# A change to a kernel

A Trainium2 kernel in Tile for eight cores. Each change is traced through the code before it is run; then its result is given, and at the end why.

## The inputs

From the reference program:

~~~python
kernel_name = 'mk_prb_d1_jaxref_r8_367c42'
_drawn_inputs = setup_float32
def setup_float32(seed: int=0):
    np.random.seed(seed)
    _w = jnp.asarray
    def _L0_attn_setup():
        import jax, jax.numpy as jnp
        import numpy as np
        EMBED_DIM = 128
        NUM_HEADS = 16
        D_K = EMBED_DIM // NUM_HEADS
        B, T = (4, 256)
        key = jax.random.key(0)
        k_x, k_wqkv, k_wo = jax.random.split(key, 3)
        x = jax.random.normal(k_x, (B, T, EMBED_DIM), dtype=jnp.float32)
        std = np.sqrt(2.0 / EMBED_DIM).astype(np.float32)
        W_qkv = jax.random.normal(k_wqkv, (EMBED_DIM, 3 * EMBED_DIM), dtype=jnp.float32) * std
        b_qkv = jnp.zeros((3 * EMBED_DIM,), dtype=jnp.float32)
        W_o = jax.random.normal(k_wo, (EMBED_DIM, EMBED_DIM), dtype=jnp.float32) * std
        b_o = jnp.zeros((EMBED_DIM,), dtype=jnp.float32)
        return {'x': x, 'W_qkv': W_qkv, 'b_qkv': b_qkv, 'W_o': W_o, 'b_o': b_o}
    _L0_attn_in = _L0_attn_setup()
    def _L0_ffn_setup():
        import jax, jax.numpy as jnp
        import numpy as np
        B, S, D, F, E, K = (2, 256, 128, 256, 8, 2)
        key = jax.random.key(0)
        ks = jax.random.split(key, 5)
        scale = 0.02
        return {'x': jax.random.normal(ks[0], (B, S, D), dtype=jnp.float32), 'Wg': jax.random.normal(ks[1], (E, D), dtype=jnp.float32) * scale, 'W1': jax.random.normal(ks[2], (E, F, D), dtype=jnp.float32) * scale, 'W2': jax.random.normal(ks[3], (E, F, D), dtype=jnp.float32) * scale, 'W3': jax.random.normal(ks[4], (E, D, F), dtype=jnp.float32) * scale}
    _L0_ffn_in = _L0_ffn_setup()
    _d = {'L0_attn_x': _L0_attn_in['x'], 'L0_attn_W_qkv': _L0_attn_in['W_qkv'], 'L0_attn_b_qkv': _L0_attn_in['b_qkv'], 'L0_attn_W_o': _L0_attn_in['W_o'], 'L0_attn_b_o': _L0_attn_in['b_o'], 'L0_ffn_Wg': _L0_ffn_in['Wg'], 'L0_ffn_W1': _L0_ffn_in['W1'], 'L0_ffn_W2': _L0_ffn_in['W2'], 'L0_ffn_W3': _L0_ffn_in['W3']}
    _x0 = _d['L0_attn_x']
    _d['L0_attn_x'] = jax.random.normal(jax.random.fold_in(jax.random.key(0), 1), (4, 512, 128), dtype=_x0.dtype)
    del _x0
    return _d
def setup_float32(seed=0):
    import zlib
    import numpy as np
    out = dict(_drawn_inputs(seed))
    spreads = {'L0_attn_b_qkv': (0.0, 0.1), 'L0_attn_b_o': (0.0, 0.345)}
    factors = {'L0_ffn_Wg': 8.0, 'L0_ffn_W1': 8.0, 'L0_ffn_W2': 8.0, 'L0_ffn_W3': 8.0}
    for name, (base, spread) in spreads.items():
        noise = np.random.default_rng([zlib.crc32(name.encode()), seed]).standard_normal(out[name].shape)
        drawn = base * np.exp(spread * noise) if base else spread * noise
        out[name] = jnp.asarray(drawn.astype(out[name].dtype))
    for name, factor in factors.items():
        out[name] = (out[name] * factor).astype(out[name].dtype)
    return out
def setup_inputs():
    return {k: jnp.asarray(v).astype(jnp.bfloat16) for k, v in setup_float32(0).items()}
~~~

## The kernel

This version passes the check below.

~~~python
import ml_dtypes
import numpy as np
import concourse.bass as bass
from concourse import mybir
from concourse.kernels.custom_comms.operand import get_peer_info
from concourse.libnrt import ArmIdentity, TRN2_NUM_CORES_PER_NODE
BF = mybir.dt.bfloat16
F32 = mybir.dt.float32
I32 = mybir.dt.int32
ACT = mybir.ActivationFunctionType
ALU = mybir.AluOpType
AX = mybir.AxisListType
ENG = mybir.EngineType
T, D, H, DK, E, F = 512, 128, 16, 8, 8, 256
NEG = -1.0e30
SCALE = float(DK) ** -0.5
SUM_LO, SUM_HI = 1.0e-18, 1.0e18
N_ARMS = 4 * TRN2_NUM_CORES_PER_NODE
def input_shard_spec():
    return {
        "L0_attn_x": (("core_a", "core_b"), None, None),
    }
def _chip(arm):
    first = int(arm) // 8 * 8
    cores = [ArmIdentity(k, n=N_ARMS) for k in range(first, first + 8)]
    return [c.pa for c in sorted(cores, key=lambda c: c.logical % 8)]
def _engines(src, dst):
    return get_peer_info(src, dst).peer_dma_mask.bit_count()
def _constants():
    iota = np.tile(np.arange(8, dtype=np.float32), (128, 1))
    hmx = np.zeros((128, 8, 64), np.float32)
    hmx[np.arange(128), (np.arange(128) // DK) % 8, :] = 1.0
    k = np.arange(128)[:, None, None]
    p = np.arange(2)[None, :, None]
    i = np.arange(64)[None, None, :]
    keep = (k <= 2 * i + p).astype(np.float32).reshape(128, 128)
    q = np.arange(128)[:, None, None]
    k = np.arange(256)[None, None, :]
    tri = np.where(k > 2 * q + p, NEG, 0.0).astype(np.float32)
    cb = np.concatenate([keep, iota], axis=1)
    return cb, hmx, tri
def kernel(tc, ins, outs):
    nc = tc.nc
    x = ins["L0_attn_x"]
    wqkv, bqkv = ins["L0_attn_W_qkv"], ins["L0_attn_b_qkv"]
    wo, bo = ins["L0_attn_W_o"], ins["L0_attn_b_o"]
    wg, w1, w2, w3 = ins["L0_ffn_Wg"], ins["L0_ffn_W1"], ins["L0_ffn_W2"], ins["L0_ffn_W3"]
    out = outs[0]
    cb_np, hmx_np, tri_np = _constants()
    cb_d = nc.inline_tensor(cb_np.astype(ml_dtypes.bfloat16), name="const_cb")
    hmx_d = nc.inline_tensor(hmx_np.astype(ml_dtypes.bfloat16), name="const_hm")
    tri_d = nc.inline_tensor(tri_np.astype(ml_dtypes.bfloat16), name="const_tri")
    with (
        tc.sbuf_pool(name="sb", bufs=1) as sb,
        tc.psum_pool(name="ps", bufs=2) as ps,
        tc.psum_pool(name="ms", bufs=3) as ms,
        tc.psum_pool(name="ps1", bufs=1) as ps1,
        nc.allow_low_precision(reason="bf16 operands"),
    ):
        order = tc.manual_schedule(engines={ENG.PE, ENG.DVE, ENG.Activation, ENG.Pool})
        order.__enter__()
        x_sb = sb.tile([128, 4, D], BF, name="x_sb")
        wqkv_sb = sb.tile([128, 384], BF, name="wqkv_sb")
        hmx = sb.tile([128, 8, 64], BF, name="hmx")
        cbt = sb.tile([128, 136], BF, name="cbt")
        xq = sb.tile([128, 2, 2, D], BF, name="xq")
        w1T = sb.tile([128, 1, E * F], BF, name="w1T")
        w2T = sb.tile([128, 1, E * F], BF, name="w2T")
        w3T = sb.tile([128, 2, E * D], BF, name="w3T")
        wo_sb = sb.tile([128, D], BF, name="wo_sb")
        bo_sb = sb.tile([1, D], BF, name="bo_sb")
        tri = sb.tile([128, 2, 256], BF, name="tri")
        nc.sync.dma_start(out=x_sb[:, 0:2], in_=x[0, 0:256].rearrange("(j p) d -> p j d", p=128))
        nc.scalar.preload_act_table_set("natural_log_exp_and_others")
        nc.scalar.dma_start(out=wqkv_sb[:], in_=wqkv[:, :])
        nc.sync.dma_start(out=x_sb[:, 2:4], in_=x[0, 256:512].rearrange("(j p) d -> p j d", p=128))
        nc.sync.dma_start(out=hmx[:], in_=hmx_d[:, :, :])
        nc.sync.dma_start(out=cbt[:], in_=cb_d[:, :])
        nc.sync.dma_start_transpose(out=w1T[:], in_=w1.rearrange("e f d -> (e f) d"))
        nc.sync.dma_start_transpose(out=w2T[:], in_=w2.rearrange("e f d -> (e f) d"))
        nc.sync.dma_start_transpose(out=w3T[:], in_=w3.rearrange("e d f -> (e d) f"))
        nc.sync.dma_start(out=tri[:], in_=tri_d[:, :, :])
        iota = cbt[:, 128:136]
        keep2 = cbt[:, 0:128].rearrange("k (p i) -> k p i", p=2)
        ident = sb.tile([128, 128], BF, name="ident")
        center = sb.tile([128, 128], BF, name="center")
        nc.vector.memset(ident[:], 0.0)
        nc.gpsimd.affine_select(
            out=ident[:], in_=ident[:], compare_op=ALU.not_equal, fill=1.0, base=0, pattern=[[-1, 128]],
            channel_multiplier=1,
        )
        zero = sb.tile([128, 512], BF, name="zero")
        nc.vector.memset(zero[:], 0.0)
        eps = sb.tile([128, 1], F32, name="eps")
        nc.vector.memset(eps[:], 1e-5)
        ones = sb.tile([128, 128], BF, name="ones")
        nc.vector.memset(ones[:], 1.0)
        pid = nc.vector.partition_id()
        par = nc.vector.snap(pid % 2, min_val=0, max_val=1)
        bqv = sb.tile([128, 2], BF, name="bqv")
        nc.gpsimd.dma_start(out=bqv[:], in_=bqkv.rearrange("(s p) -> p s", s=3)[:, 0::2])
        wgT = sb.tile([128, 8], BF, name="wgT")
        nc.gpsimd.dma_start(out=wgT[:], in_=wg.rearrange("e d -> d e"))
        nc.gpsimd.dma_start(
            out=xq[:].rearrange("q a c d -> q a (c d)"), in_=x[0].rearrange("(a q c) d -> q a (c d)", a=2, c=2)
        )
        nc.gpsimd.dma_start(out=wo_sb[:], in_=wo[:, :])
        nc.gpsimd.dma_start(out=bo_sb[:], in_=bo[:].rearrange("(o d) -> o d", o=1))
        P = sb.tile([128, 4, H, 4, 64], BF, name="P")
        vaug = sb.tile([128, 4, H, DK + 1], BF, name="vaug")
        recv = [sb.tile([128, 4, 2, D], BF, name=f"recv{a}") for a in range(2)]
        bq = sb.tile([128, 1], F32, name="bq")
        bv = sb.tile([128, 128], BF, name="bv")
        KT = sb.tile([128, 512], BF, name="KT")
        selv = sb.tile([128, 64], BF, name="selv")
        nc.vector.tensor_copy(
            selv[:].unsqueeze(2), ident[:].rearrange("p (i c) -> p i c", c=2)[:, :, bass.ds(par, 1)]
        )
        nc.vector.tensor_scalar(center[:], ident[:], -1.0 / D, None, op0=ALU.add)
        nc.gpsimd.memset(vaug[:, :, :, DK : DK + 1], 1.0)
        nc.gpsimd.tensor_copy(bq[:], bqv[:, 0:1])
        nc.gpsimd.tensor_copy(bv[:], bqv[:, 1:2].to_broadcast([128, 128]))
        nc.gpsimd.memset(P[:, 1, :, 0, :].bitcast(F32), 0.0)
        bank = ps1.tile([128, 512], F32, name="bank")
        av = bank[:, 0:288].rearrange("p (a h d) -> p a h d", a=2, h=H)
        av0 = nc.tensor.matmul(
            bank[:], lhsT=zero[:, 0:128], rhs=zero[:], start=True, stop=False, skip_group_check=True,
        )
        def after(ins, first):
            tc.add_manual_dep(
                ins.ins, first.ins.name,
                mybir.DependencyInfo(mybir.DependencyClass.NoSync, mybir.DependencyReason.DATA),
                reason="psum group order",
            )
        def accumulate(dst, first, lhsT, rhs):
            m = nc.tensor.matmul(dst, lhsT=lhsT, rhs=rhs, start=False, stop=False, skip_group_check=True)
            after(m, first)
        def spin(n, w=224):
            for _ in range(n):
                accumulate(bank[:, 288 : 288 + w], av0, zero[:, 0:128], zero[:, 0:w])
        spin(7)
        st = sb.tile([128, 4, 6], F32, name="st")
        mv = sb.tile([128, 4, 2], F32, name="mv")
        lnv = sb.tile([128, 4], F32, name="lnv")
        rstd = sb.tile([128, 4], F32, name="rstd")
        rsb = sb.tile([128, 4], BF, name="rsb")
        def stats(a):
            for j in (2 * a, 2 * a + 1):
                nc.vector.bn_stats(st[:, j, :], x_sb[:, j, :])
            for j in (2 * a, 2 * a + 1):
                nc.vector.bn_aggr(mv[:, j, :], st[:, j, :])
        def inverse_std(a):
            two = slice(2 * a, 2 * a + 2)
            nc.scalar.activation(lnv[:, two], mv[:, two, 1], ACT.Ln, bias=eps[:])
            return two
        rT = sb.tile([128, 4, 128], BF, name="rT")
        xro = sb.tile([128, 2, 128], BF, name="xro")
        xoT = sb.tile([128, 2, 128], BF, name="xoT")
        rso = sb.tile([128, 2, 128], BF, name="rso")
        rsk = sb.tile([128, 4, 128], BF, name="rsk")
        wc = sb.tile([128, 384], BF, name="wc")
        wcq = ms.tile([128, 128], F32, name="wcq", tag="ms")
        rtp0 = ms.tile([128, 2, 128], BF, name="rtp0", tag="ms")
        rbp0 = ms.tile([128, 128], F32, name="rbp0", tag="ms")
        wck = ps.tile([128, 256], F32, name="wck", tag="sc")
        k0 = ps.tile([128, 256], F32, name="k0", tag="sc")
        def flip_x(a, dst):
            for f in range(2):
                nc.tensor.transpose(dst[:, f, :], x_sb[:, 2 * a + f, :], ident[:])
        def mine(dst, src):
            nc.vector.tensor_copy(
                dst.rearrange("p (f i) -> p f i", f=2).unsqueeze(3),
                src.rearrange("p f (i c) -> p f i c", c=2)[:, :, :, bass.ds(par, 1)],
            )
        qT = sb.tile([128, 256], BF, name="qT")
        QE = sb.tile([128, 8, 4, 64], BF, name="QE")
        def scale_q(a, q, r):
            dst = qT[:, 128 * a : 128 * a + 128]
            nc.vector.tensor_tensor(dst, q, r, op=ALU.mult)
        def bias_q(a):
            dst = qT[:, 128 * a : 128 * a + 128]
            nc.vector.tensor_scalar(dst, dst, bq[:], SCALE, op0=ALU.add, op1=ALU.mult)
        def expand_q(t, eng=nc.vector):
            eng.tensor_tensor(
                QE[:, :, t, :], qT[:, 64 * t : 64 * t + 64].unsqueeze(1).to_broadcast([128, 8, 64]), hmx[:],
                op=ALU.mult,
            )
        keep = sb.tile([128, 64], BF, name="keep")
        def scores(j, t, between=None):
            scale = rstd[:, j : j + 1] if t < 2 else 1.0
            s = ps.tile([128, 2, 8, 64], F32, name="s", tag="sc")
            for r in range(2):
                rows = slice(64 * r, 64 * r + 64)
                nc.tensor.matmul(
                    s[:, r, :, :], lhsT=KT[rows, 128 * j : 128 * j + 128], rhs=QE[rows, :, t, :],
                    start=True, stop=True,
                )
            if between is not None:
                between()
            nc.scalar.activation(
                P[:, j, :, t, :], s[:].rearrange("p r h i -> p (r h) i"), ACT.Exp, scale=scale
            )
        def mask(j, eng=nc.vector):
            eng.tensor_tensor(
                P[:, j, :, j, :], P[:, j, :, j, :], keep[:].unsqueeze(1).to_broadcast([128, H, 64]), op=ALU.mult
            )
        def attend(a, j):
            for h in range(H):
                accumulate(
                    av[:, a, h, :], av0, P[:, j, h, 2 * a : 2 * a + 2, :].rearrange("p t i -> p (t i)"),
                    vaug[:, j, h, :],
                )
        rcp = sb.tile([128, 2, H], F32, name="rcp")
        at = sb.tile([128, 2, H, DK], BF, name="at")
        fine = sb.tile([128, 2, 2, H], F32, name="fine")
        good = sb.tile([128, 2, H], BF, name="good")
        def normalize():
            nc.vector.reciprocal(rcp[:], av[:, :, :, DK])
            nc.vector.tensor_tensor(
                at[:], av[:, :, :, 0:DK], rcp[:].unsqueeze(3).to_broadcast([128, 2, H, DK]), op=ALU.mult
            )
        atT = sb.tile([128, 2, 128], BF, name="atT")
        def turn(copy):
            for a in range(2):
                nc.tensor.transpose(fin[:, a, :], at[:, a, :, :].rearrange("p h d -> p (h d)"), ident[:])
            copy(atT[:], fin[:])
        xoc = sb.tile([128, 2, D], F32, name="xoc")
        def residual():
            t = ms.tile([128, D], F32, name="cst", tag="ms")
            nc.tensor.matmul(t[:], lhsT=ones[0:1, :], rhs=bo_sb[:], start=True, stop=False)
            nc.tensor.matmul(t[:], lhsT=bv[:], rhs=wo_sb[:], start=False, stop=True)
            yield
            nc.vector.tensor_tensor(
                xoc[:].unsqueeze(2), t[:].unsqueeze(1).unsqueeze(1).to_broadcast([128, 2, 1, D]),
                xq[:, :, bass.ds(par, 1), :], op=ALU.add,
            )
        def project(a):
            accumulate(accs[a], starts[a], atT[:, a, :], wo_sb[:])
        wgc = sb.tile([128, 2, 8], BF, name="wgc")
        gate = sb.tile([128, 2, 8], BF, name="gate")
        rsn = sb.tile([128, 2], F32, name="rsn")
        m8 = sb.tile([128, 2, 8], F32, name="m8")
        i8 = sb.tile([128, 2, 8], mybir.dt.uint32, name="i8")
        i8f = sb.tile([128, 2, 2], F32, name="i8f")
        dm = sb.tile([128, 2], F32, name="dm")
        e2 = sb.tile([128, 2], F32, name="e2")
        pr = sb.tile([128, 2, 2], F32, name="pr")
        pick = sb.tile([128, 2, 2, 8], F32, name="pick")
        rslo = sb.tile([128, 4], BF, name="rslo")
        def gating_scores():
            gps = ms.tile([128, 3, 8], F32, name="gps", tag="ms")
            for a in range(2):
                for k in range(2):
                    nc.tensor.matmul(gps[:, a, :], lhsT=xro[:, a, :], rhs=wgc[:, k, :], start=k == 0, stop=k == 1)
                for f in range(2):
                    for k, part in enumerate((rsb, rslo)):
                        nc.tensor.matmul(
                            gps[64 * f : 64 * f + 64, 2, a : a + 1], lhsT=selv[:],
                            rhs=part[:, 2 * a + f : 2 * a + f + 1], start=k == 0, stop=k == 1,
                        )
            return gps
        def gating_steps(gps):
            for a in range(2):
                nc.vector.max(m8[:, a, :], gps[:, a, :])
            nc.vector.tensor_copy(rsn[:], gps[:, 2, 0:2])
            yield
            nc.vector.tensor_tensor(dm[:], m8[:, :, 1], m8[:, :, 0], op=ALU.subtract)
            for a in range(2):
                nc.vector.max_index(i8[:, a, :], m8[:, a, :], gps[:, a, :])
            yield
            nc.vector.tensor_tensor(dm[:], dm[:], rsn[:], op=ALU.mult)
            nc.vector.tensor_copy(i8f[:], i8[:, :, 0:2])
            yield
        def gating_exp():
            nc.scalar.activation(e2[:], dm[:], ACT.Exp)
        def weight_steps():
            nc.vector.tensor_scalar(pr[:, :, 0], e2[:], 1.0, None, op0=ALU.add)
            nc.vector.tensor_tensor(
                pick[:], iota.unsqueeze(1).unsqueeze(1).to_broadcast([128, 2, 2, 8]),
                i8f[:].unsqueeze(3).to_broadcast([128, 2, 2, 8]), op=ALU.is_equal,
            )
            yield
            nc.vector.reciprocal(pr[:, :, 0], pr[:, :, 0])
            yield
            nc.vector.tensor_tensor(pr[:, :, 1], pr[:, :, 0], e2[:], op=ALU.mult)
            yield
            nc.vector.tensor_tensor(pick[:], pick[:], pr[:].unsqueeze(3).to_broadcast([128, 2, 2, 8]), op=ALU.mult)
            yield
            nc.vector.tensor_tensor(gate[:], pick[:, :, 0, :], pick[:, :, 1, :], op=ALU.add)
        xe = sb.tile([128, E, 2, 128], BF, name="xe")
        def gate_x(half):
            gb = ms.tile([128, 4, 2, 128], BF, name="gb", tag="ms")
            for n in range(4):
                for a in range(2):
                    e = 4 * half + n
                    nc.tensor.transpose(gb[:, n, a, :], gate[:, a, e : e + 1].to_broadcast([128, 128]), ident[:])
            nc.vector.tensor_tensor(
                xe[:, 4 * half : 4 * half + 4, :, :], gb[:], xoT[:].unsqueeze(1).to_broadcast([128, 4, 2, 128]),
                op=ALU.mult,
            )
        def exp_std(dst, two):
            nc.scalar.activation(dst[:, two], lnv[:, two], ACT.Exp, scale=-0.5)
        def spread_keys(a, t):
            for f in range(2):
                j = 2 * a + f
                nc.tensor.transpose(t[:, f, :], rsb[:, j : j + 1].to_broadcast([128, 128]), ident[:])
        stats(0)
        flip_x(0, rtp0)
        spin(1)
        nc.tensor.matmul(wcq[:], lhsT=center[:], rhs=wqkv_sb[:, 0:128], start=True, stop=True)
        nc.tensor.matmul(wck[:], lhsT=center[:], rhs=wqkv_sb[:, 128:384], start=True, stop=True)
        nc.scalar.copy(rT[:, 0:2, :], rtp0[:])
        two = inverse_std(0)
        exp_std(rsb, two)
        nc.scalar.copy(wc[:, 128:384], wck[:])
        nc.vector.tensor_copy(wc[:, 0:128], wcq[:])
        mine(xro[:, 0, :], rT[:, 0:2, :])
        spin(1)
        rtp1 = ms.tile([128, 2, 128], BF, name="rtp1", tag="ms")
        flip_x(1, rtp1)
        q0 = ms.tile([128, 128], F32, name="q0", tag="ms")
        nc.tensor.matmul(q0[:], lhsT=wc[:, 0:128], rhs=xro[:, 0, :], start=True, stop=True)
        for f in range(2):
            nc.tensor.matmul(
                rbp0[:, 64 * f : 64 * f + 64], lhsT=rsb[:, f : f + 1].to_broadcast([128, 128]), rhs=selv[:],
                start=True, stop=True,
            )
        for j in (2, 3):
            nc.vector.bn_stats(st[:, j, :], x_sb[:, j, :])
        for j in (2, 3):
            nc.vector.bn_aggr(mv[:, j, :], st[:, j, :])
        q0s = sb.tile([128, 128], BF, name="q0s")
        nc.scalar.copy(q0s[:], q0[:])
        nc.scalar.copy(rT[:, 2:4, :], rtp1[:])
        nc.tensor.matmul(k0[:], lhsT=wc[:, 128:256], rhs=rT[:, 0:2, :], start=True, stop=True)
        q1 = ms.tile([128, 136], F32, name="q1", tag="ms")
        rbp1 = ms.tile([128, 2, 128], BF, name="rbp1", tag="ms")
        spin(1)
        k1 = ps.tile([128, 256], F32, name="k1", tag="sc")
        nc.tensor.matmul(k1[:], lhsT=wc[:, 128:256], rhs=rT[:, 2:4, :], start=True, stop=True)
        scale_q(0, q0s[:], rbp0[:])
        bias_q(0)
        mine(xro[:, 1, :], rT[:, 2:4, :])
        first_two, two = two, inverse_std(1)
        nc.scalar.copy(KT[:, 0:256], k0[:])
        exp_std(rsb, two)
        exp_std(rstd, two)
        nc.scalar.copy(rso[:, 0, :], rbp0[:])
        exp_std(rstd, first_two)
        nc.gpsimd.tensor_tensor(rslo[:], rstd[:], rsb[:], op=ALU.subtract)
        nc.gpsimd.memset(P[:, 3, :, 2, :].bitcast(F32), 0.0)
        for a in range(2):
            nc.gpsimd.memset(recv[a][:].bitcast(F32), 0.0)
        spin(1)
        nc.tensor.matmul(q1[:, 128:136], lhsT=center[:], rhs=wgT[:], start=True, stop=True)
        spin(1, 128)
        nc.scalar.copy(wgc[:, 0, :], q1[:, 128:136])
        expand_q(0)
        spread_keys(1, rbp1)
        scores(0, 0)
        expand_q(1)
        nc.vector.tensor_copy(rsk[:, 2:4, :], rbp1[:])
        nc.vector.tensor_tensor(wgc[:, 1, :], q1[:, 128:136], wgc[:, 0, :], op=ALU.subtract)
        spin(1, 128)
        nc.vector.tensor_tensor(KT[:, 256:512], k1[:], rsk[:, 2:4, :].rearrange("p f k -> p (f k)"), op=ALU.mult)
        mine(rso[:, 1, :], rsk[:, 2:4, :])
        nc.tensor.matmul(q1[:, 0:128], lhsT=wc[:, 0:128], rhs=xro[:, 1, :], start=True, stop=True)
        gps = gating_scores()
        scores(0, 1)
        scale_q(1, q1[:, 0:128], rso[:, 1, :])
        nc.vector.tensor_copy(keep[:].unsqueeze(1), keep2[:, bass.ds(par, 1), :])
        steps = gating_steps(gps)
        next(steps)
        bias_q(1)
        next(steps)
        next(steps)
        gating_exp()
        expand_q(2)
        expand_q(3, nc.gpsimd)
        mask(0, nc.gpsimd)
        scores(1, 1)
        xc = ms.tile([128, 256], F32, name="xc", tag="ms")
        nc.tensor.matmul(xc[:], lhsT=center[:], rhs=xro[:].rearrange("p a i -> p (a i)"), start=True, stop=True)
        vps = ms.tile([128, 4, H, DK], F32, name="vps", tag="ms")
        for j in range(4):
            nc.tensor.matmul(vps[:, j, :, :], lhsT=rT[:, j, :], rhs=wc[:, 256:384], start=True, stop=True)
        rbp2 = ms.tile([128, 2, 128], BF, name="rbp2", tag="ms")
        spread_keys(0, rbp2)
        spin(2)
        scores(2, 2)
        steps = weight_steps()
        nc.vector.tensor_tensor(
            xoT[:].rearrange("p a i -> p (a i)"), xc[:], rso[:].rearrange("p a i -> p (a i)"), op=ALU.mult
        )
        next(steps)
        next(steps)
        nc.vector.tensor_tensor(
            KT[:, 0:256], KT[:, 0:256], rbp2[:].rearrange("p f k -> p (f k)"), op=ALU.mult
        )
        next(steps)
        for _ in steps:
            pass
        nc.vector.tensor_tensor(
            vaug[:, :, :, 0:DK], vps[:], rstd[:].unsqueeze(2).unsqueeze(3).to_broadcast([128, 4, H, DK]), op=ALU.mult
        )
        rest = residual()
        next(rest)
        spin(3)
        scores(3, 3)
        mask(1, nc.gpsimd)
        gate_x(0)
        scores(0, 2)
        gate_x(1)
        for _ in rest:
            pass
        scores(1, 2)
        mask(2, nc.gpsimd)
        mask(3, nc.gpsimd)
        for a in range(2):
            nc.gpsimd.memset(recv[a][:, 0, 0, 0:2], 0.0)
        def first(a, quad):
            h1 = ps.tile([128, 4, 2, 128], F32, name="h1", tag="sc")
            for n in range(4):
                for s in range(2):
                    nc.tensor.matmul(
                        h1[:, n, s, :], lhsT=w1T[:, 0, (8 * quad + 2 * n + s) * 128 : (8 * quad + 2 * n + s + 1) * 128], rhs=xoT[:, a, :], start=True, stop=True
                    )
            return h1
        def silu(h1, lo, hi):
            sl = sb.tile([128, hi - lo, 2, 128], BF, name="sl", bufs=6)
            nc.scalar.activation(sl[:], h1[:, lo:hi], ACT.Silu)
            return sl
        def second(a, pair, h2=None):
            if h2 is None:
                h2 = ms.tile([128, 2, 2, 128], F32, name="h2", tag="ms")[:]
            for n in range(2):
                for s in range(2):
                    e = 2 * pair + n
                    nc.tensor.matmul(
                        h2[:, n, s, :], lhsT=w2T[:, 0, (2 * e + s) * 128 : (2 * e + s + 1) * 128], rhs=xe[:, e, a, :], start=True, stop=True
                    )
            return h2
        def hidden(sl, h2, eng=nc.vector):
            hid = sb.tile([128, 2, 2, 128], BF, name="hid", bufs=8)
            eng.tensor_tensor(hid[:], sl, h2, op=ALU.mult)
            return hid
        accs, starts = [None, None], [None, None]
        def third(a, pair, hid):
            for n in range(2):
                for s in range(2):
                    w = w3T[:, s, (2 * pair + n) * D : (2 * pair + n + 1) * D]
                    if starts[a] is None:
                        starts[a] = nc.tensor.matmul(
                            accs[a], lhsT=hid[:, n, s, :], rhs=w, start=True, stop=False, skip_group_check=True
                        )
                    else:
                        accumulate(accs[a], starts[a], hid[:, n, s, :], w)
        kept = {}
        def keep_second(a, pair):
            h2 = second(a, pair)
            kept[a, pair] = sb.tile([128, 2, 2, 128], BF, name=f"h2_{a}{pair}")
            nc.vector.tensor_copy(kept[a, pair][:], h2)
        sl, hid, h1 = {}, {}, {}
        def hide(a, pair, eng=nc.vector):
            hid[a, pair] = hidden(
                sl[a, pair // 2][:, 2 * (pair % 2) : 2 * (pair % 2) + 2], kept[a, pair][:], eng
            )
        attend(0, 0)
        scores(0, 3)
        keep_second(0, 0)
        keep_second(0, 1)
        scores(1, 3)
        keep_second(0, 2)
        scores(2, 3)
        nc.scalar.preload_act_table_set("silu_and_others")
        keep_second(0, 3)
        attend(0, 1)
        keep_second(1, 0)
        h1[0, 0] = first(0, 0)
        sl[0, 0] = silu(h1[0, 0], 0, 4)
        attend(1, 0)
        keep_second(1, 1)
        h1[0, 1] = first(0, 1)
        sl[0, 1] = silu(h1[0, 1], 0, 4)
        attend(1, 1)
        keep_second(1, 2)
        attend(1, 3)
        h1[1, 0] = first(1, 0)
        sl[1, 0] = silu(h1[1, 0], 0, 4)
        hide(0, 0)
        hide(0, 1, nc.gpsimd)
        attend(1, 2)
        accs[0] = ms.tile([128, D], F32, name="acc0", tag="ms")[:]
        accs[1] = bank[:, 0:128]
        hide(0, 2)
        h1[1, 1] = first(1, 1)
        sla = silu(h1[1, 1], 0, 2)
        slb = silu(h1[1, 1], 2, 4)
        normalize()
        third(0, 0, hid[0, 0])
        nc.gpsimd.tensor_scalar(fine[:, 0], rcp[:], 1.0 / SUM_HI, None, op0=ALU.is_ge)
        nc.gpsimd.tensor_scalar(fine[:, 1], rcp[:], 1.0 / SUM_LO, None, op0=ALU.is_le)
        nc.gpsimd.tensor_tensor(good[:], fine[:, 0], fine[:, 1], op=ALU.mult)
        third(0, 1, hid[0, 1])
        fin = ms.tile([128, 2, 128], BF, name="fin", tag="ms")
        turn(nc.scalar.copy)
        h2b = ps.tile([128, 2, 512], F32, name="h2b", tag="sc")
        h2d = h2b[:, 0, :].rearrange("p (n s i) -> p n s i", n=2, s=2)
        second(1, 3, h2d)
        hide(0, 3)
        hide(1, 0)
        hide(1, 1, nc.gpsimd)
        third(0, 2, hid[0, 2])
        cntf = sb.tile([1, 1], F32, name="cntf")
        cpc = sb.tile([1, 32], F32, name="cpc")
        cps = ms.tile([128, 32], F32, name="cps", tag="ms")
        nc.tensor.matmul(cps[:], lhsT=ones[:], rhs=good[:].rearrange("p a h -> p (a h)"), start=True, stop=True)
        nc.scalar.activation(cpc[:], cps[0:1], ACT.Copy, accum_out=cntf[:])
        hid[1, 2] = hidden(sla[:], kept[1, 2][:])
        hid[1, 3] = hidden(slb[:], h2d)
        third(0, 3, hid[0, 3])
        third(1, 0, hid[1, 0])
        project(0)
        project(1)
        third(1, 1, hid[1, 1])
        third(1, 2, hid[1, 2])
        all_good = int(np.float32(2 * H * 128).view(np.int32))
        count = nc.values_load(cntf[0:1, 0:1].bitcast(I32), min_val=0, max_val=all_good)
        with tc.If(count < all_good):
            with tc.For_i(0, 8, 1) as hh:
                qs = sb.tile([128, 256], BF, name="qs")
                nc.vector.tensor_copy(
                    qs[:].unsqueeze(1), QE[:, bass.ds(hh, 1), :, :].rearrange("p h t i -> p h (t i)")
                )
                for g in range(2):
                    rows = slice(64 * g, 64 * g + 64)
                    for a in range(2):
                        n = 2 * a + 2
                        sf = ps.tile([128, 2, 256], F32, name="sf", tag="sc")
                        nc.tensor.matmul(
                            sf[:, 0 : a + 1].rearrange("q a k -> q (a k)"),
                            lhsT=qs[rows, 128 * a : 128 * a + 128],
                            rhs=KT[rows, 0 : 256 * (a + 1)], start=True, stop=True,
                        )
                        sm = sb.tile([128, 2, 256], F32, name="sm", tag="sm")
                        if a:
                            nc.vector.tensor_copy(sm[:, 0, :], sf[:, 0, :])
                        nc.vector.tensor_tensor(
                            sm[:, a, :].unsqueeze(1), sf[:, a, :].unsqueeze(1),
                            tri[:, bass.ds(par, 1), :], op=ALU.add,
                        )
                        mx = sb.tile([128, 1], F32, name="mx", tag="mx")
                        nc.vector.tensor_reduce(
                            mx[:], sm[:, 0 : a + 1, :].rearrange("q a k -> q (a k)"), axis=AX.X, op=ALU.max
                        )
                        nc.vector.tensor_scalar(mx[:], mx[:], -1.0, None, op0=ALU.mult)
                        pf = sb.tile([128, 512], BF, name="pf", tag="pf")
                        nc.scalar.activation(
                            pf[:, 0 : 256 * (a + 1)],
                            sm[:, 0 : a + 1, :].rearrange("q a k -> q (a k)"), ACT.Exp, bias=mx[:],
                        )
                        pt = ps.tile([128, 4, 128], BF, name="pt", tag="sc")
                        for j in range(n):
                            nc.tensor.transpose(pt[:, j, :], pf[:, 128 * j : 128 * j + 128], ident[:])
                        pts = sb.tile([128, 4, 128], BF, name="pts", tag="pts")
                        nc.vector.tensor_copy(pts[:, 0:n, :], pt[:, 0:n, :])
                        avf = ps.tile([128, DK + 1], F32, name="avf", tag="sc")
                        for j in range(n):
                            nc.tensor.matmul(
                                avf[:], lhsT=pts[:, j, :],
                                rhs=vaug[:, j, bass.ds(hh + 8 * g, 1), :].rearrange("p h d -> p (h d)"),
                                start=j == 0, stop=j == n - 1,
                            )
                        rf = sb.tile([128, 1], F32, name="rf", tag="rf")
                        nc.vector.reciprocal(rf[:], avf[:, DK : DK + 1])
                        nc.vector.tensor_scalar(
                            at[:, a, bass.ds(hh + 8 * g, 1), :].rearrange("p h d -> p (h d)"), avf[:, 0:DK], rf[:],
                            None, op0=ALU.mult,
                        )
            turn(nc.vector.tensor_copy)
            for a in range(2):
                starts[a] = None
                for pair in range(4 - a):
                    third(a, pair, hid[a, pair])
                project(a)
        third(1, 3, hid[1, 3])
        order.__exit__(None, None, None)
        o = [sb.tile([128, D], BF, name=f"o{a}") for a in range(2)]
        for a in range(2):
            nc.vector.tensor_tensor(o[a][:], accs[a], xoc[:, a, :], op=ALU.add)
        with tc.collective(
            replica_groups=[list(range(8))], shared_outs=[recv[0][:], recv[1][:]], sems=2
        ) as cc:
            arrived = cc.sems
            for arm in tc.SwitchCoreId([ENG.Pool], n=N_ARMS):
                rank = arm.logical % 8
                cores = _chip(arm)
                if rank:
                    peer = get_peer_info(arm.pa, cores[0])
                    for a in range(2):
                        cc.remote_dma(
                            recv[a][:, rank // 2, rank % 2, :], o[a][:], remote_sem=arrived[a],
                            pid=peer.peer_pid, routing_id=peer.peer_routing_id,
                            dma_engine_mask=peer.peer_dma_mask,
                        )
                else:
                    cc.wait_entry_barrier(synchronizes=[recv[0][:], recv[1][:]])
                    for a in range(2):
                        cc.wait_inc(arrived[a], sum(_engines(c, arm.pa) for c in cores[1:]), acquire=[recv[a][:]])
        ov = out.rearrange("b (a q p) d -> q b a p d", a=2, p=2)
        for a in range(2):
            nc.sync.dma_start(out=ov[:, 0, a, 0, :], in_=o[a][:])
        for a in range(2):
            nc.scalar.dma_start(out=ov[:, 0, a, 1, :], in_=recv[a][:, 0, 1, :])
            nc.sync.dma_start(
                out=ov[:, 1:4, a].rearrange("q b p d -> q b (p d)"),
                in_=recv[a][:, 1:4].rearrange("q b p d -> q b (p d)"),
            )
~~~

## The check

Each version is built for the chip and then run in the instruction-level simulator with its race detector on. The run must end, and the outputs must be finite and agree with the reference within bounds. A version can fail by a data race, a semaphore race, a deadlock, NaN or inf, wrong values, a read of memory that it has not written, or a refusal by the build. The simulator fills memory that was never written with NaN and refuses most reads of bytes that still belong to an earlier tile. Tile gives a tile its slot at its first write; tiles of one tag take their slots in the order in which the code first writes them, while other ready work may be reordered; a deadlock over slots is found when the kernel is built.

## Change 1, to the kernel above

~~~diff
--- before.py
+++ after.py
@@ -212,7 +212,7 @@
                 )
         rcp = sb.tile([128, 2, H], F32, name="rcp")
         at = sb.tile([128, 2, H, DK], BF, name="at")
-        fine = sb.tile([128, 2, 2, H], F32, name="fine")
+        fine = sb.tile([128, 2, H], F32, name="fine")
         good = sb.tile([128, 2, H], BF, name="good")
         def normalize():
             nc.vector.reciprocal(rcp[:], av[:, :, :, DK])
@@ -220,10 +220,9 @@
                 at[:], av[:, :, :, 0:DK], rcp[:].unsqueeze(3).to_broadcast([128, 2, H, DK]), op=ALU.mult
             )
         atT = sb.tile([128, 2, 128], BF, name="atT")
-        def turn(copy):
+        def turn():
             for a in range(2):
                 nc.tensor.transpose(fin[:, a, :], at[:, a, :, :].rearrange("p h d -> p (h d)"), ident[:])
-            copy(atT[:], fin[:])
         xoc = sb.tile([128, 2, D], F32, name="xoc")
         def residual():
             t = ms.tile([128, D], F32, name="cst", tag="ms")
@@ -498,32 +497,28 @@
         slb = silu(h1[1, 1], 2, 4)
         normalize()
         third(0, 0, hid[0, 0])
-        nc.gpsimd.tensor_scalar(fine[:, 0], rcp[:], 1.0 / SUM_HI, None, op0=ALU.is_ge)
-        nc.gpsimd.tensor_scalar(fine[:, 1], rcp[:], 1.0 / SUM_LO, None, op0=ALU.is_le)
-        nc.gpsimd.tensor_tensor(good[:], fine[:, 0], fine[:, 1], op=ALU.mult)
+        nc.gpsimd.tensor_scalar(fine[:], rcp[:], 1.0 / SUM_HI, 1.0 / SUM_LO, op0=ALU.max, op1=ALU.min)
+        nc.gpsimd.tensor_tensor(good[:], fine[:], rcp[:], op=ALU.is_equal)
         third(0, 1, hid[0, 1])
         fin = ms.tile([128, 2, 128], BF, name="fin", tag="ms")
-        turn(nc.scalar.copy)
+        turn()
         h2b = ps.tile([128, 2, 512], F32, name="h2b", tag="sc")
         h2d = h2b[:, 0, :].rearrange("p (n s i) -> p n s i", n=2, s=2)
         second(1, 3, h2d)
         hide(0, 3)
         hide(1, 0)
         hide(1, 1, nc.gpsimd)
-        third(0, 2, hid[0, 2])
         cntf = sb.tile([1, 1], F32, name="cntf")
         cpc = sb.tile([1, 32], F32, name="cpc")
         cps = ms.tile([128, 32], F32, name="cps", tag="ms")
         nc.tensor.matmul(cps[:], lhsT=ones[:], rhs=good[:].rearrange("p a h -> p (a h)"), start=True, stop=True)
         nc.scalar.activation(cpc[:], cps[0:1], ACT.Copy, accum_out=cntf[:])
+        nc.scalar.copy(atT[:], fin[:])
+        third(0, 2, hid[0, 2])
         hid[1, 2] = hidden(sla[:], kept[1, 2][:])
         hid[1, 3] = hidden(slb[:], h2d)
         third(0, 3, hid[0, 3])
         third(1, 0, hid[1, 0])
-        project(0)
-        project(1)
-        third(1, 1, hid[1, 1])
-        third(1, 2, hid[1, 2])
         all_good = int(np.float32(2 * H * 128).view(np.int32))
         count = nc.values_load(cntf[0:1, 0:1].bitcast(I32), min_val=0, max_val=all_good)
         with tc.If(count < all_good):
@@ -577,12 +572,12 @@
                             at[:, a, bass.ds(hh + 8 * g, 1), :].rearrange("p h d -> p (h d)"), avf[:, 0:DK], rf[:],
                             None, op0=ALU.mult,
                         )
-            turn(nc.vector.tensor_copy)
-            for a in range(2):
-                starts[a] = None
-                for pair in range(4 - a):
-                    third(a, pair, hid[a, pair])
-                project(a)
+            turn()
+            nc.vector.tensor_copy(atT[:], fin[:])
+        for a in range(2):
+            project(a)
+        third(1, 2, hid[1, 2])
+        third(1, 1, hid[1, 1])
         third(1, 3, hid[1, 3])
         order.__exit__(None, None, None)
         o = [sb.tile([128, D], BF, name=f"o{a}") for a in range(2)]
~~~

### Trace

1. Hunks in order.
 - `fine` shrinks from `[128, 2, 2, H]` to `[128, 2, H]`, F32.
 - `turn` loses its `copy` argument and the `copy(atT[:], fin[:])` line.
 - The two compares and a product on Pool become one clamp (`max`, then `min`) and one `is_equal` against `rcp`.
 - `turn()` now does transposes only. `nc.scalar.copy(atT[:], fin[:])` moves behind the `cpc` activation, and `third(0, 2, ...)` moves behind the `cps` matmul.
 - `project(0)`, `project(1)`, `third(1, 1)` and `third(1, 2)` leave the place before the `If`.
 - The fallback no longer restarts the accumulators; it only refreshes `atT`.
 - After the `If` come `project(a)` for both a, then `third(1, 2)`, `third(1, 1)`, `third(1, 3)`.

2. The guard. Does the new test accept the same values? `fine` = min(max(rcp, 1e-18), 1e18), and `good` is 1 where it equals `rcp`. A value inside the range passes through both operations without arithmetic, so equality is exact. rcp = 0 gives 1e-18, which is not equal. rcp = +inf gives 1e18, not equal. A NaN in `rcp` compares unequal whatever the clamp gives. A negative value becomes 1e-18, not equal. The range is the old one, including its ends.

3. Shapes and legality there. `fine[:]`, `rcp[:]` and `good[:]` are all `[128, 2, 16]`, all in SBUF, so Pool touches no PSUM. `good` is BF16 holding 0 or 1, which is exact, and `allow_low_precision` is open. `fine` has no other reader in the printed code. `is_equal` in a `tensor_tensor` is already used on DVE for `pick`; the Trainium skill does not list ALU operations per engine for Pool, so a small legality doubt remains. The read of `fine` follows its write on the same engine, each core on its own 16 partitions, and Tile tracks it.

4. The count. `cps` = ones^T times good gives 128 per column when all are good; 32 columns summed by `accum_out` give 4096, and `2 * H * 128` = 4096. The constant still matches.

5. Slots of tag `ms`, 3 buffers of one bank each. Late first writes run h2(1,1), h2(1,2), acc0 (`third(0, 0)`), fin (`turn()`), cps. Does the longer life of `fin` starve `cps`? acc0, fin and cps together are three, and `cps` needs only the slot of an earlier h2, which the DVE copy in `keep_second` frees. No `ms` tile comes after `cps`. `fin` is also written in the fallback, so its slot was already held that far. There is room.

6. Queue order, for a deadlock. The code fixes the order of PE, DVE, ACT and Pool.
 - PE: third(0,0), third(0,1), transposes, second(1,3), cps matmul, third(0,2), third(0,3), third(1,0).
 - DVE: hide(0,2), normalize, hide(0,3), hide(1,0), hidden(1,2), hidden(1,3).
 - Pool: hide(0,1), clamp, equal, hide(1,1).
 - ACT: sla, slb, cpc, atT copy.

 The cps matmul waits for `good`, which waits for `rcp` from `normalize`, which waits only for `attend`. ACT `cpc` waits for PE cps, and the atT copy waits for transposes issued earlier on PE. third(0,2) waits for hid(0,2), which DVE wrote before `normalize`. hidden(1,3) waits for second(1,3), ahead of cps on PE. No arrow returns, so no cycle forms.

7. Does moving the copy of `atT` leave any reader ahead of it? The only readers are the two `project` calls, now after the `If`. The ACT copy is ahead of the `If` on every path, so the bytes are always written. With the branch taken, DVE overwrites `atT`; that copy must follow the ACT copy and precede the PE reads. These are accesses to one tile, which Tile orders, also across the block; the old code had values made inside the `If` read after it too (`accs`).

8. `fin` in the fallback: PE transposes write it again after the ACT copy has read it. Is that unordered? Both name the same tile, so the write after read is tracked, and the bank is neither acc0's nor cps's. `at` is rewritten by DVE after the first transposes read it, also one tile.

9. Accumulators. acc0 gets `start=True` in third(0,0), then pairs 1, 2 and 3, then project(0): 4 pairs and one projection. `bank[:, 0:128]` gets `start=True` in third(1,0), then project(1), pairs 2, 1, 3: again all four and one projection. Sums merely change order. With no `starts[a] = None`, is anything double counted when the branch is taken? The first projection no longer happens before the branch, so nothing has to be discarded; a bad `at` never reaches either accumulator.

10. The has_written bits. The PSUM page of the Trainium skill says a first matmul clears the whole bank on its quadrants. third(1,0) clears `bank` after `normalize` has read `av`, and nothing accumulates into `av` or spins later. cps and the fallback's `sc` tiles sit in other banks, so their starts do not touch the open sums in acc0 and `bank` during the `If`. The sums survive it.

11. `starts[1]` is now an instruction ahead of the `If`, used by `accumulate` after it through a `NoSync` edge. Could that edge be refused? The old code used an edge from inside the `If` to third(1,3) outside it, a harder crossing; PE issue order satisfies the new one.

12. `hid` has 8 buffers, and the eight pairs each take one, so holding (1,1), (1,2) and (1,3) past the `If` recycles nothing. The `sc` tiles h1[1,1] and h2b are both read before the `If`, so `sf`, `pt` and `avf` get their slots. For `o[a]`, DVE reads `accs[a]` after the last matmul on each, by tile tracking.

13. Weighing. No fault is found. The riskiest new access is `project(a)` reading `atT` after a conditional rewrite; the unconditional `nc.scalar.copy(atT[:], fin[:])` ahead of the `If` closes it for the untaken path and Tile's tracking for the taken one. Left over are the Pool `is_equal` and the builder's treatment of the conditional writer, both minor. The forecast is a pass.

Verdict before the run: it passes the check (chance of passing: 88 in 100).

### Result

The version was refused by the build.

~~~text
AssertionError: tensor_tensor on nc.gpsimd: is_equal with in0 dt.float32, in1 dt.float32 and out dt.bfloat16 has no Pool-engine datapath: with a floating-point out the Pool engine runs only pow, or add, subtract and mult on floating-point inputs (neuron-cc: NCC_IBIR766 "the Pool engine only supports pow/add/subtract/mult for float TensorTensor", or NCC_IXCG966 / NCC_IXCG083 when in0 is a 32- or 64-bit integer); use nc.vector.tensor_tensor
~~~

## Trying a fix

The message refuses a `tensor_tensor` on `nc.gpsimd` with `is_equal`, float32 in0 and in1, and bfloat16 out: with a floating-point output, Pool runs only pow, add, subtract and mult. Change 1 set this off with `nc.gpsimd.tensor_tensor(good[:], fine[:], rcp[:], op=ALU.is_equal)`. There `fine` and `rcp` are F32 and `good` is BF. Step 3 left Pool `is_equal` as a doubt. The old product used `mult`, and its compares were `tensor_scalar` calls. The repair can run the same equality on an engine that has it. DVE already runs `is_equal` for `pick`, and the message names `nc.vector.tensor_tensor`. A subtract on Pool would change what `cps` counts. The other printed Pool `tensor_tensor` calls use only `mult` or `subtract`, so one line needs mending.

~~~diff
--- before.py
+++ after.py
@@ -499,5 +499,5 @@
         third(0, 0, hid[0, 0])
         nc.gpsimd.tensor_scalar(fine[:], rcp[:], 1.0 / SUM_HI, 1.0 / SUM_LO, op0=ALU.max, op1=ALU.min)
-        nc.gpsimd.tensor_tensor(good[:], fine[:], rcp[:], op=ALU.is_equal)
+        nc.vector.tensor_tensor(good[:], fine[:], rcp[:], op=ALU.is_equal)
         third(0, 1, hid[0, 1])
         fin = ms.tile([128, 2, 128], BF, name="fin", tag="ms")
~~~

DVE takes the comparison, so the refused form is gone, and the 4096 count is unchanged. DVE now waits after `normalize` for the Pool clamp, which needs only `rcp` and the earlier `hide(0, 1, nc.gpsimd)`; both come from DVE work already ahead, so no cycle forms. Shapes and slots stay as they were. What remains is a second fault hidden by the early refusal, perhaps in the accumulation carried across the `If`. A pass is likely. Chance of passing: 87 in 100.

The patched version passed the check.

The run confirms that `is_equal` on `nc.vector` builds and passes; the patched version was not run on a chip. The patch cures the fault for the check. It gives up Pool's compare: DVE waits for the clamp before `hide(0, 3)`; clamping on `nc.vector` too would avoid that handoff. The forecast's "both come from DVE work already ahead" is false: `hide(0, 1, nc.gpsimd)` runs on Pool and reads `sl[0, 0]` from ACT.

## Why change 1 failed

The deciding rule comes from the build's message alone: for a floating-point output, a comparison of two tensors is not among the operations that Pool's `tensor_tensor` runs. Before the change, both limits were tested against constants, one `tensor_scalar` each, and the two results were only multiplied, so no tensor was compared with another on Pool.

On a chip. The build refuses this version, so no program exists and nothing reaches a chip.

The trace in hindsight. Step 3 reached the right line and let it go. It noted that `is_equal` in a `tensor_tensor` "is already used on DVE for `pick`", recorded "a small legality doubt remains", and step 13 called that doubt minor. Legality on the Vector engine says nothing about Pool.

The printed code gave a warning: every other `tensor_tensor` sent to `nc.gpsimd` is a `mult` or a `subtract` (`rslo`, the masks, `expand_q(3, nc.gpsimd)`, the `hide` calls with `nc.gpsimd`, the old `good`), while the one two-tensor `is_equal` stood on `nc.vector`. That pattern does not prove the rule, which is the builder's, but it marked this operation on Pool as new and untested, to be ranked first.

Step 4's 4096 holds for the refused version and for the patched version alike. The refusal says nothing against the slots and sums of steps 5 to 12. The patched version keeps them, adds one comparison to the DVE queue of step 6, and passed the check.

To carry over. When a change gives a Pool `tensor_tensor` a new operation, check that operation for Pool with those input and output dtypes: here the builder accepts only pow, or add, subtract and mult on floating-point inputs, for a floating-point output, and use of the same operation on the Vector engine is no evidence.
